# A change to a kernel

A Trainium2 kernel in Tile. Each change is traced through the code before it is run; then its result is given, and at the end why.

## The inputs

From the reference program:

~~~python
kernel_name = 'mk_adaln_attn_ffn_d2_seqx_r4_dc7b98'
~~~

The reference program's inputs, by name, type and shape:

~~~text
x: float32 [2, 1024, 256]
condB_tauraws: float32 [2]
cond_256: float32 [2, 64]
condB_bn2: float32 [2]
cond_1024: float32 [2, 256]
itok_B_0_2: int32 [2]
condB_zX: float32 [2]
condB_zY: float32 [2]
condB_zR: float32 [2]
itok_B_0_7: int32 [2]
L0_cond_tau_ctx: float32 []
L0_cond_Wg: float32 [256, 512]
L0_cond_bg: float32 [256]
L0_cond_Wn1: float32 [64, 256]
L0_cond_bn1: float32 [64]
L0_cond_Wsoma: float32 [256, 256]
L0_cond_bsoma: float32 [256]
L0_cond_Wtemp: float32 [256, 256]
L0_cond_btemp: float32 [256]
L0_cond_Wout: float32 [256, 256]
L0_cond_gamma: float32 [256]
L0_cond_beta: float32 [256]
L0_attn_ln1_w: float32 [256]
L0_attn_ln1_b: float32 [256]
L0_attn_in_proj_w: float32 [1160, 256]
L0_attn_conv_w: float32 [640, 4]
L0_attn_conv_b: float32 [640]
L0_attn_dt_bias: float32 [8]
L0_attn_A_log: float32 [8]
L0_attn_D: float32 [8]
L0_attn_norm_w: float32 [512]
L0_attn_out_proj_w: float32 [256, 512]
L0_attn_ln2_w: float32 [256]
L0_attn_ln2_b: float32 [256]
L0_attn_mlp_w1: float32 [1024, 256]
L0_attn_mlp_b1: float32 [1024]
L0_attn_mlp_w2: float32 [256, 1024]
L0_attn_mlp_b2: float32 [256]
L0_cond2_W1: float32 [256, 64]
L0_cond2_b1: float32 [64]
L0_cond2_v: float32 [64]
L0_ffn_keys: float32 [16, 256]
L0_ffn_w1: float32 [16, 1024, 256]
L0_ffn_b1: float32 [16, 1024]
L0_ffn_w2: float32 [16, 256, 1024]
L0_ffn_b2: float32 [16, 256]
L0_ffn_rw: float32 [16, 256]
L0_ffn_rb: float32 [16]
L1_attn_Wq: float32 [256, 256]
L1_attn_Wk: float32 [256, 256]
L1_attn_Wv: float32 [256, 256]
L1_attn_Wo: float32 [256, 256]
L1_attn_lambda_q1: float32 [32]
L1_attn_lambda_k1: float32 [32]
L1_attn_lambda_q2: float32 [32]
L1_attn_lambda_k2: float32 [32]
L1_attn_gamma: float32 [64]
L1_cond2_weight: float32 [8, 256, 256]
L1_cond2_bias: float32 [8, 256]
L1_ffn_wg: float32 [256, 8]
L1_ffn_w1: float32 [8, 256, 1024]
L1_ffn_b1: float32 [8, 1024]
L1_ffn_w2: float32 [8, 1024, 256]
L1_ffn_b2: float32 [8, 256]
~~~

## The kernel

This version passes the check below. Parts that the changes do not touch are left out, as marked.

~~~python
import math
from contextlib import ExitStack
import numpy as np
import concourse.bacc as bacc
import concourse.bass as bass
import concourse.tile as tile
from concourse import mybir
from concourse.bass_utils import run_bass_kernel_spmd
F32 = mybir.dt.float32
I32 = mybir.dt.int32
AF = mybir.ActivationFunctionType
ALU = mybir.AluOpType
AX = mybir.AxisListType
PSUM = bass.MemoryType.PSUM
DRAM = bass.MemoryType.DRAM
P = 128
B, L, D = 2, 1024, 256
NT = L // P
NH, HP, NS = 8, 64, 64
DI = NH * HP
E0, F0, TOPK = 16, 1024, 4
E1, F1 = 8, 1024
BLK = 256
NB = (B * L * TOPK - E0) // BLK + E0
# ... lines 25 to 27 left out
CAP = int(1.25 * B * L / E1)
AH, HD = 4, 32
LAMBDA_INIT = 0.8 - 0.6 * math.exp(-0.3 * 2)
EPS = 1e-5
W = 276
PACKS = {
# ... lines 34 to 39 left out
    "cols": [("bg", (2,)), ("bn1", (1,)), ("bsoma", (2,)), ("btemp", (2,)), ("Wn2", (2,)), ("blend", (2, 2)),
             ("ln1w", (2,)), ("ln1b", (2,)), ("ln2w", (2,)), ("ln2b", (2,)), ("cw", (4, 4)), ("cb", (4,)),
             ("bcw", (4,)), ("bcb", (1,)), ("normw", (4,)), ("mb1", (8,)), ("c2b1", (1,)), ("v", (1,)),
             ("gam", (1,)), ("gb1", (E1, 8))],
    "rows": [("tau", (3,)), ("bn2", (2,)), ("zX", (2,)), ("zY", (2,)), ("zR", (2,)), ("dtb", (NH,)), ("Alog", (NH,)),
             ("Dh", (NH,)), ("gamma", (D,)), ("beta", (D,)), ("mb2", (D,)), ("rb", (E0,)), ("lq", (2, HD)),
             ("lk", (2, HD))],
# ... lines 47 to 53 stand in the diff
def views(pack, t):
    out, at = {}, 0
    for name, shape in PACKS[pack]:
        n = math.prod(shape)
        v = t[:, at : at + n]
        if len(shape) == 2:
# ... lines 60 to 63 left out
def forward(ctx, tc, a):
    nc = tc.nc
    vec, act, pe, pool = nc.vector, nc.scalar, nc.tensor, nc.gpsimd
    keep = ctx.enter_context(tc.tile_pool(name="keep", bufs=1))
    dram = ctx.enter_context(tc.tile_pool(name="dram", bufs=1, space=DRAM))
    X = []
    def load(name, src, pool_=keep):
# ... lines 71 to 73 left out
    C = load("cols", a["cols"])
    block1 = ExitStack()
    bpool = block1.enter_context(tc.tile_pool(name="xa", bufs=1, side="right"))
    block_i = ExitStack()
    ipool = block_i.enter_context(tc.tile_pool(name="wi", bufs=1, side="right", reuse_waits="tile"))
    block0 = ExitStack()
    wp, ap_, tp = (
        block0.enter_context(tc.tile_pool(name=n, bufs=k, reuse_waits="tile")) for n, k in (("a1", 1), ("a2", 2), ("a3", 2))
    )
    xTs = [ap_.tile([P, 2, L], F32, tag="xT", name="xT") for b in range(B)]
# ... lines 84 to 86 left out
    R = load("rows", a["rows"].partition_broadcast(P))
    WA.update(load("we", a["we"], wp))
    nc.sync.dma_start(out=xTs[1], in_=a["xT"][1])
    K = load("consts", a["consts"])
    ids = keep.tile([P, 4], I32, tag="ids", name="ids")
# ... lines 92 to 94 left out
    WC = load("wc", a["wc"])
    for b in range(B):
        X.append(keep.tile([P, NT, W], F32, tag=f"X{b}", name=f"X{b}"))
    ident, ones = K["ident"], K["ones"]
# ... lines 99 to 105 stand in the diff
    vec.tensor_scalar_add(alpha, alpha, 1.0)
    vec.reciprocal(alpha, alpha)
    bmax = keep.tile([P, 2], F32, tag="bmax", name="bmax")
    bl = keep.tile([P, 2, 2], F32, tag="bl", name="bl")
    vec.tensor_max(bmax, C["blend"][:, :, 0], C["blend"][:, :, 1])
    vec.tensor_sub(bl, C["blend"], bmax.unsqueeze(2).to_broadcast([P, 2, 2]))
# ... lines 112 to 126 left out
    pt = keep.tile([P, 2], F32, tag="pt", name="pt")
# ... lines 128 to 140 left out
    def rstd_of(out, in_, scale=1.0):
        act.activation(out, in_, AF.Sqrt, bias=eps, scale=scale)
        vec.reciprocal(out, out)
    def transposed(dst, src, ps, evac, tag="tr"):
        for g in range(L // 512):
            for k in range(2):
                t = ps.tile([P, 512], F32, tag=tag, name="tr")
                for j in range(4):
                    pe.transpose(t[:, j * P : (j + 1) * P], src[:, 4 * g + j, k * P : (k + 1) * P], ident)
                evac(k, dst[:, k, g * 512 : (g + 1) * 512], t)
    turn = [0]
    def copy(out, in_):
        turn[0] += 1
        (vec.tensor_copy if turn[0] % 2 else act.copy)(out, in_)
    xa = [bpool.tile([P, NT, D], F32, tag=f"xa{b}", name=f"xa{b}") for b in range(B)]
    def normalised(dst, src, tp, b):
        mv = tp.tile([P, NT, 2], F32, tag=f"lmv{b}", name="lmv")
        rs = tp.tile([P, NT], F32, tag=f"lrs{b}", name="lrs")
        mr = tp.tile([P, NT], F32, tag=f"lmr{b}", name="lmr")
# ... lines 160 to 170 left out
    with block0, tc.tile_pool(name="aps", bufs=2, space=PSUM, reuse_waits="tile") as ps:
        soma, ema, gated, mod, h1 = (
            [ap_.tile(shape, F32, tag=t, name=t) for b in range(B)]
            for t, shape in (
                ("soma", [P, 2, L]), ("ema", [P, 2, L]), ("gated", [P, 2, L]), ("mod", [P, 2, L]), ("h1", [NS, L]),
            )
        )
# ... lines 178 to 227 left out
        for b in range(B):
# ... lines 229 to 240 left out
            mv = tp.tile([P, NT, 2], F32, tag=f"mv{b}", name="mv")
            for i in range(NT):
# ... lines 243 to 247 left out
                st = tp.tile([P, 6], F32, tag=f"st{b}", name="st")
# ... lines 249 to 251 left out
            rs = tp.tile([P, NT], F32, tag=f"rs{b}", name="rs")
            rstd_of(rs, mv[:, :, 1])
            for i in range(NT):
                vec.scalar_tensor_tensor(xa[b][:, i], xa[b][:, i], mv[:, i, 0:1], R["gamma"], ALU.subtract, ALU.mult)
                vec.scalar_tensor_tensor(xa[b][:, i], xa[b][:, i], rs[:, i : i + 1], R["beta"], ALU.mult, ALU.add)
            normalised(X[b], xa[b], tp, b)
# ... lines 258 to 275 stand in the diff
                    pe.transpose(t[:, j * P : (j + 1) * P], hn[:, j, k * P : (k + 1) * P], ident)
# ... lines 277 to 282 stand in the diff
    with tc.tile_pool(name="b1", bufs=1, reuse_waits="tile") as bp:
        xs, bc, sz, dt = (
            [bp.tile(shape, F32, tag=f"{t}{b}", name=f"{t}{b}") for b in range(B)]
            for t, shape in (("xs", [P, 4, L + 3]), ("bc", [NS, 2, L]), ("sz", [P, NT, DI]), ("dt", [P, NT, NH]))
        )
        with tc.tile_pool(name="b2", bufs=2, reuse_waits="tile") as cp, tc.tile_pool(
            name="b3", bufs=1, reuse_waits="tile"
        ) as sp_, tc.tile_pool(
            name="bps", bufs=2, space=PSUM, reuse_waits="tile"
# ... lines 292 to 360 left out
        with tc.tile_pool(name="b5", bufs=1, reuse_waits="tile") as sp, tc.tile_pool(
            name="b6", bufs=2, reuse_waits="tile"
        ) as tp, tc.tile_pool(name="bp1", bufs=2, space=PSUM, reuse_waits="tile") as p1, tc.tile_pool(
            name="bp2", bufs=1, space=PSUM, reuse_waits="tile"
        ) as p2:
            av, ecs, esuf, etot = (
# ... lines 367 to 373 stand in the diff
                    p = p2.tile([P, NT, NH], F32, tag="g", name="pg")
                    pe.matmul(p, lhsT=mat, rhs=av[b], start=True, stop=True)
                    act.activation(dst[b], p, AF.Exp)
            S = [None, None]
            for i, b in [(i, b) for i in range(NT) for b in range(B)]:
                tok = slice(i * P, (i + 1) * P)
# ... lines 380 to 383 left out
                pool.tensor_mul(ua, K["U"].unsqueeze(1).to_broadcast([P, NH, P]), per_head(av, P))
# ... lines 385 to 392 left out
                vec.tensor_mul(gm, pg, K["U"])
# ... lines 394 to 418 left out
                    pst = p2.tile([NS, NH, HP], F32, tag="st", name="pst")
# ... lines 420 to 431 left out
                for c in range(4):
                    pe.transpose(pt_[:, c], gy[:, c * P : (c + 1) * P], ident)
                gT = tp.tile([P, 4, P], F32, tag="gT", name="gT")
                act.copy(gT, pt_)
                po = p2.tile([P, D], F32, tag="o", name="po")
# ... lines 437 to 451 stand in the diff
    def over_e(t, shape):
        return t.unsqueeze(2).to_broadcast(shape)
    route = ExitStack()
    rp = route.enter_context(tc.tile_pool(name="r1", bufs=1, reuse_waits="tile"))
    def r_(name, shape=full):
        return rp.tile(shape, F32, tag=name, name=name)
# ... lines 458 to 468 stand in the diff
            for f in range(8):
                p = ps.tile([P, 512], F32, tag="mm", name="mm")
                for k in range(2):
                    pe.matmul(
                        p, lhsT=WB["m1"][:, k, f * P : (f + 1) * P], rhs=h2[:, k, g * 512 : (g + 1) * 512],
                        start=k == 0, stop=k == 1,
                    )
                act.activation(hh[:, f], p, AF.Gelu, bias=C["mb1"][:, f : f + 1])
            for j in range(4):
# ... lines 478 to 484 stand in the diff
    def pooling(b, cp, ps):
        xT = cp.tile([P, 2, L], F32, tag="xT", name="xT")
        for g in range(2):
# ... lines 488 to 495 left out
        for g in range(2):
            cols = slice(g * 512, (g + 1) * 512)
# ... lines 498 to 523 left out
        mx = pre
# ... lines 525 to 529 left out
        vec.tensor_sub(dm, K["U"], ident)
# ... lines 531 to 536 left out
        act.activation(ET, ET, AF.Exp, scale=-1.0)
        vec.tensor_mul(ET, ET, dm.unsqueeze(1).to_broadcast([P, NT, P]))
        NF = 2 * NT
        wide = [P, NT, NF]
# ... lines 541 to 546 left out
        act.activation(wf, wf, AF.Exp, scale=-1.0)
# ... lines 548 to 557 left out
        act.activation(fT, fT, AF.Exp, scale=-1.0)
# ... lines 559 to 561 left out
        vec.tensor_scalar(cnt, K["jp1"], is0[:, b : b + 1], None, ALU.mult)
# ... lines 563 to 565 left out
        DX = D + 1 + E0
        pl = cp.tile([P, NT, DX], F32, tag="xT", name="pl")
# ... lines 568 to 572 left out
        for j in range(NT):
# ... lines 574 to 578 left out
            vec.reciprocal(r, r)
            vec.tensor_scalar(pl[:, j], p, r, None, ALU.mult)
            junk = cp.tile([P, D], F32, tag=f"junk{j % 2}", name="junk")
# ... lines 582 to 591 stand in the diff
        vec.tensor_add(lg_, lg_, rowb.unsqueeze(1).to_broadcast(half))
        for n in range(b * NT, (b + 1) * NT):
            vec.max(m8[:, n], lg[:, n])
        thr = over_e(m8[:, mine, TOPK - 1], half)
        vec.tensor_tensor(gt_, lg_, thr, ALU.is_gt)
        vec.tensor_tensor(eq_, lg_, thr, ALU.is_equal)
# ... lines 598 to 607 left out
    def weights_of(b):
        mine = slice(b * NT, (b + 1) * NT)
        wt_, ngt_ = wt[:, mine], ngt[:, mine]
        vec.tensor_sub(wt_, lg[:, mine], over_e(m8[:, mine, 0], half))
        act.activation(wt_, wt_, AF.Exp)
        vec.tensor_mul(wt_, wt_, gt[:, mine])
# ... lines 614 to 622 stand in the diff
    whose = [rp.tile([P, n, E0], F32, tag=f"whose{s}", name=f"whose{s}") for s, n in enumerate(widths)]
    fcut = rp.tile([P, E0], F32, tag="fcut", name="fcut")
    def slots(s, cp, ps):
        T, nb = (NT, N)[s], widths[s]
        shape = [P, T, E0]
        def c_(name, shape_):
            return cp.tile(shape_, F32, tag=name, name=name)
        def bank(shape_):
            n = math.prod(shape_[1:])
            t = ps.tile([P, 512], F32, tag="mm", name="mm")[: shape_[0], :n]
            return t.rearrange("p (a b) -> p a b", a=shape_[1]) if len(shape_) == 3 else t
        place, tot, run = c_("place", shape), c_("tot", [P, E0, T]), c_("run", [P, E0, T])
        ptot = bank(shape)
        pe.matmul(ptot, lhsT=ones, rhs=gt[:, :T], start=True, stop=True)
        pcum = bank(shape)
        pe.matmul(pcum, lhsT=K["U"], rhs=gt[:, :T], start=True, stop=True)
# ... lines 639 to 673 left out
        si, hi_i, lo_i = (cp.tile([P, TOPK, T], I32, tag=t, name=t) for t in ("si", "hi_i", "lo_i"))
        hi, lo_ = c_("hi", [P, TOPK, T]), c_("lo_", [P, TOPK, T])
# ... lines 676 to 685 left out
        pinv = bank([2 * nb, P])
        wide = [P, NT, 2 * nb]
# ... lines 688 to 690 left out
                hot = cp.tile(wide, F32, tag=f"hot{k % 2}", name="hot")
                vec.tensor_tensor(
                    hot, K["half"][:, : 2 * nb].unsqueeze(1).to_broadcast(wide), over_e(hi[:, k, tiles], wide),
# ... lines 694 to 696 left out
                    at_ = cp.tile([P, P], F32, tag=f"at{n % 8}", name="at_")
# ... lines 698 to 720 left out
        inv = c_("inv", [2 * nb, P])
        vec.tensor_copy(inv, pinv)
        pinv = bank([P, 2 * nb])
        pe.transpose(pinv, inv, ident[: 2 * nb, : 2 * nb])
        none = c_("none", [P, 2 * nb])
        vec.tensor_scalar(none, pinv, 0.0, K["pad"], ALU.is_equal, ALU.mult)
        vec.scalar_tensor_tensor(idx[s], pinv, 1.0, none, ALU.subtract, ALU.add)
    with tc.tile_pool(name="cs", bufs=3, space=PSUM, reuse_waits="tile") as cs:
        with ExitStack() as c0:
            cp0 = c0.enter_context(tc.tile_pool(name="c0", bufs=1, reuse_waits="tile"))
# ... lines 731 to 750 stand in the diff
                with tc.tile_pool(name="d1", bufs=1, reuse_waits="tile") as cp:
                    slots(0, cp, cs)
                mlp(1, tp, ps, h2[1])
        block1.close()
        late = ctx.enter_context(tc.tile_pool(name="late", bufs=1, side="right", reuse_waits="tile"))
        block2 = ExitStack()
        wpool = block2.enter_context(tc.tile_pool(name="dw", bufs=3, side="right", reuse_waits="tile"))
        tp = block2.enter_context(tc.tile_pool(name="d3", bufs=2, reuse_waits="tile"))
        with tc.tile_pool(name="c1", bufs=1, reuse_waits="tile") as cp:
            pooling(1, cp, cs)
            with tc.tile_pool(name="d2", bufs=1, reuse_waits="tile") as cp:
                slots(1, cp, cs)
        with tc.tile_pool(name="fps", bufs=2, space=PSUM, reuse_waits="tile") as ps:
            got = {}
            def fetch(q):
# ... lines 766 to 768 left out
                nc.sync.dma_start(out=w, in_=a["f0w"][bass.ds(e, 1)].rearrange("o p c -> p (o c)"))
                b2 = tp.tile([P, D], F32, tag="b2", name="b2", bufs=3)
                nc.sync.dma_start(
                    out=b2, in_=a["f0b2"][bass.ds(e, 1), :].rearrange("o c -> (o c)").partition_broadcast(P)
                )
# ... lines 774 to 780 stand in the diff
            def turned(q):
                gx = got[q][2]
                t = ps.tile([P, 2, BLK], F32, tag="t", name="t", bufs=1)
# ... lines 784 to 789 left out
            def block(q, follow, after):
                s, j = q
                w, b2, gx, gT = got.pop(q)
# ... lines 793 to 835 left out
                        vec.tensor_scalar(lin[b], K["lap"], R["zX"][:, b : b + 1], None, ALU.mult)
# ... lines 837 to 846 left out
        for b in range(B):
            for g in range(2):
                rows = slice(b * L + g * 512, b * L + (g + 1) * 512)
                nc.sync.dma_start(
                    out=X[b][:, 4 * g : 4 * g + 4, 0:D], in_=acc[rows, :].rearrange("(i p) c -> p i c", p=P)
                )
        block2.close()
# ... lines 854 to 859 stand in the diff
        name="fs", bufs=2, space=PSUM, reuse_waits="tile"
    ) as p_s, tc.tile_pool(name="ft", bufs=1, space=PSUM, reuse_waits="tile") as p_t, tc.tile_pool(
# ... lines 862 to 874 stand in the diff
            return p_m.tile([P, 512], F32, tag="mm", name="mm")
        def project(b):
            yp = up_.tile([P, 2, L + 2], F32, tag="yp", name="yp")
            du = up_.tile([P, 2, L], F32, tag="du", name="du")
# ... lines 879 to 889 left out
                t1 = up_.tile([P, L], F32, tag="t1", name="t1").rearrange("p (k q) -> p k q", k=2)
# ... lines 891 to 925 left out
        def normed(b, g):
            cols = slice(g * 512, (g + 1) * 512)
            sq = up_.tile([P, L], F32, tag="t1", name="sq").rearrange("p (c q) -> p c q", c=2)
# ... lines 929 to 949 left out
            rT = up_.tile([AH, 512], F32, tag="rT", name="rT")
# ... lines 951 to 957 left out
            for i in range(4):
                p = bank()
                for k in range(2):
                    pe.matmul(
                        p[:, :D], lhsT=an[:, k, i * P : (i + 1) * P], rhs=wo[:, k], start=k == 0, stop=k == 1
                    )
# ... lines 964 to 969 stand in the diff
        def queries(s):
            b, g, c, i = steps[s]
# ... lines 972 to 1021 left out
        def summed(s):
# ... lines 1023 to 1031 left out
            copy(aT[b][:, c, g * 512 : (g + 1) * 512], po)
        fill = []
        for _ in project(0):
# ... lines 1035 to 1041 stand in the diff
                    next(fill[0])
                    return
                except StopIteration:
                    fill.pop(0)
        def close(s):
            b, g, c, i = steps[s]
            differences(s)
            turned(s, 0)
            turned(s, 1)
            if i % 4 == 3:
# ... lines 1052 to 1057 stand in the diff
        for s, (b, g, c, i) in enumerate(steps):
            softmax(s, 0)
            scores(s, 2)
# ... lines 1061 to 1067 left out
                    queries(s + 1)
                scores(s + 1, 0)
            softmax(s, 3)
# ... lines 1071 to 1076 stand in the diff
    def expert_weights(wp, e, w1, w2):
        t1 = wp.tile([P, 2, 1024], F32, tag="w1", name="w1")
        t2 = wp.tile([P, 8, D], F32, tag="w2", name="w2")
# ... lines 1080 to 1197 stand in the diff
            def fetch(e):
                gx = tp.tile([P, HALVES, 2 * D], F32, tag="gx", name="gx", bufs=3)
                for s, n in parts:
                    pool.indirect_dma_start(
                        out=gx[:n, s], out_offset=None, in_=ytab,
# ... lines 1203 to 1207 left out
            def turned(e):
                gx, b2 = got[e]
# ... lines 1210 to 1246 left out
def by_rows(w):
    return np.ascontiguousarray(w.reshape(-1, P, *w.shape[1:]).swapaxes(0, 1))
# ... lines 1249 to 1257 left out
def constants():
    i, j = np.arange(P)[:, None], np.arange(P)[None, :]
    t8 = np.arange(NT)
    lap = np.zeros((D, D), np.float32)
    for c in range(D):
        lap[c, c] -= 2
# ... lines 1264 to 1282 stand in the diff
        "half": np.tile(np.arange(2 * NB).astype(f), (P, 1)), "pad": (B * L + 1 + i).astype(f),
    }
def arrays(v):
# ... lines 1286 to 1293 left out
    return {
# ... lines 1295 to 1325 left out
        "f0w": np.ascontiguousarray(np.concatenate([
            f0["w1"].reshape(E0, F0, 2, P).transpose(0, 3, 2, 1).reshape(E0, P, 2 * F0),
            f0["w2"].reshape(E0, D, 8, P).transpose(0, 3, 2, 1).reshape(E0, P, 8 * D),
            f0["b1"].reshape(E0, 8, P).swapaxes(1, 2),
        ], 2)),
        "f1w1": np.ascontiguousarray(f1["w1"].reshape(E1, 2, P, F1).swapaxes(1, 2)),
        "f1w2": np.ascontiguousarray(f1["w2"].reshape(E1, 8, P, D).swapaxes(1, 2)),
# ... lines 1333 to 1338 stand in the diff
    given = {f"in_{k}": x for k, x in arrays(inputs).items()}
    aps = {
        k[3:]: nc.dram_tensor(k, x.shape, mybir.dt.from_np(x.dtype), kind="ExternalInput").ap()
        for k, x in given.items()
    }
    aps["out"] = nc.dram_tensor("out", (B, L, D), F32, kind="ExternalOutput").ap()
# ... lines 1345 to 1348 left out
~~~

## The check

Each version is built for the chip and then run in the instruction-level simulator with its race detector on. The run must end, and the outputs must be finite and agree with the reference within bounds. A version can fail by a data race, a semaphore race, a deadlock, NaN or inf, wrong values, a read of memory that it has not written, or a refusal by the build. The simulator fills memory that was never written with NaN and refuses most reads of bytes that still belong to an earlier tile. Tile gives a tile its slot at its first write; tiles of one tag take their slots in the order in which the code first writes them, while other ready work may be reordered; a deadlock over slots is found when the kernel is built. The race detector takes semaphore waits and drains, with what follows from them, as order. Queue order serves between TensorE's matmuls and transposes, except in the row-tile case below; on another engine it does not order a compute instruction's write after an earlier compute instruction's read, whatever the distance. It also counts as data races, when nothing orders them, two engines on one PSUM bank and 32-partition quadrant, reads included; two matmuls from different row tiles of one tiling mode into one bank and quadrant; and two Pool instructions in which different Q7 cores both read or both write the same 16 partitions, the cores being counted from each operand's start partition. A wait on an engine's compute instruction covers its earlier compute instructions. Most reads of SBUF or PSUM bytes last written under another tensor's name are refused, padding included.

## Change 1, to the kernel above

~~~diff
--- before.py
+++ after.py
@@ -47,7 +47,7 @@
     "consts": [("ident", (P,)), ("U", (P,)), ("SL", (P,)), ("ones", (P,)), ("jp1", (NT,)), ("smj", (NT,)),
                ("r16", (NT * E0,)), ("tid1", (B * NT,)), ("m256", (B * L // BLK,)), ("jrow", (NB,)), ("lane", (P,)),
                ("half", (2 * NB,)), ("wm", (NT * 2 * NT,)), ("own", (2, NT)), ("pad", (1,))],
-    "late": [("neg", (P,)), ("lap", (2, D)), ("r8", (P,)), ("rt", (P,)), ("eoff", (P,)), ("qsel", (4,)), ("hcol", (2,)), ("hsel", (2, P))],
+    "late": [("lap", (2, D)), ("r8", (NT * E1,)), ("e3", (E1,)), ("qsel", (4,)), ("hcol", (2,)), ("hsel", (2, P))],
 }
 def width(pack):
     return sum(math.prod(s) for _, s in PACKS[pack])
@@ -99,7 +99,7 @@
     eps = keep.tile([P, 1], F32, tag="eps", name="eps")
     vec.memset(eps, EPS)
     ytab = dram.tile([B * L + P, 2 * D], F32, tag="ytab", name="ytab")
-    prow = dram.tile([B * L + P, D + E0], F32, tag="prow", name="prow")
+    prow = [dram.tile([B * L + P, D + E0], F32, tag=f"prow{s}", name=f"prow{s}") for s in range(2)]
     acc = dram.tile([B * L + P, D], F32, tag="acc", name="acc")
     alpha = keep.tile([P, 3], F32, tag="alpha", name="alpha")
     act.activation(alpha, R["tau"], AF.Exp)
@@ -258,18 +258,23 @@
             if b == 0:
                 transposed(hT0, X[0], ps, to_hT, tag="mm0")
     def layernorm_T(dst, src, w, bias, tp, ps):
-        mv = tp.tile([P, NT, 2], F32, tag="mv", name="mv")
-        rs = tp.tile([P, NT], F32, tag="rs", name="rs")
+        mv = keep.tile([P, NT, 2], F32, tag="mv", name="mv", bufs=2)
+        rs = keep.tile([P, NT], F32, tag="rs", name="rs", bufs=2)
         for i in range(NT):
-            st = tp.tile([P, 6], F32, tag="st", name="st")
+            st = keep.tile([P, 6], F32, tag="st", name="st", bufs=2)
             vec.bn_stats(st, src[:, i])
             vec.bn_aggr(mv[:, i], st)
         rstd_of(rs, mv[:, :, 1])
+        mr = keep.tile([P, NT], F32, tag="mr", name="mr", bufs=2)
+        vec.scalar_tensor_tensor(mr, mv[:, :, 0], -1.0, rs, ALU.mult, ALU.mult)
         for g in range(L // 512):
             hn = tp.tile([P, 4, D], F32, tag="hn", name="hn")
             for j in range(4):
                 i = 4 * g + j
-                vec.tensor_scalar(hn[:, j], src[:, i], mv[:, i, 0:1], rs[:, i : i + 1], ALU.subtract, ALU.mult)
+                if j % 2:
+                    vec.tensor_scalar(hn[:, j], src[:, i], mv[:, i, 0:1], rs[:, i : i + 1], ALU.subtract, ALU.mult)
+                else:
+                    act.activation(hn[:, j], src[:, i], AF.Identity, bias=mr[:, i : i + 1], scale=rs[:, i : i + 1])
             for k in range(2):
                 t = ps.tile([P, 512], F32, tag="tr", name="tr")
                 for j in range(4):
@@ -277,6 +282,7 @@
                 vec.tensor_scalar(
                     dst[:, k, g * 512 : (g + 1) * 512], t, w[:, k : k + 1], bias[:, k : k + 1], ALU.mult, ALU.add
                 )
+    ss = [keep.tile([P, NT], F32, tag=f"ss{b}", name=f"ss{b}") for b in range(B)]
     wo2 = WB["outp"]
     for c in range(4):
         vec.tensor_scalar(wo2[:, c], wo2[:, c], C["normw"][:, c : c + 1], None, ALU.mult)
@@ -367,7 +373,6 @@
                 [sp.tile([P, NT, NH], F32, tag=f"{t}{b}", name=f"{t}{b}") for b in range(B)]
                 for t in ("av", "ecs", "esuf", "etot")
             )
-            ss = [sp.tile([P, NT], F32, tag=f"ss{b}", name=f"ss{b}") for b in range(B)]
             for b in range(B):
                 vec.tensor_mul(av[b], dt[b], negA.unsqueeze(1).to_broadcast([P, NT, NH]))
                 for dst, mat in ((ecs, K["U"]), (esuf, K["SL"]), (etot, ones)):
@@ -437,15 +442,6 @@
                 for c in range(4):
                     pe.matmul(po, lhsT=gT[:, c], rhs=wo2[:, c], start=c == 0, stop=c == 3)
                 copy(X[b][:, i, 0:D], po)
-            for b in range(B):
-                rs = sp.tile([P, NT], F32, tag=f"rs{b}", name="rs")
-                rstd_of(rs, ss[b], 1.0 / DI)
-                for i in range(NT):
-                    vec.scalar_tensor_tensor(
-                        xa[b][:, i], X[b][:, i, 0:D], rs[:, i : i + 1], xa[b][:, i], ALU.mult, ALU.add
-                    )
-                nc.sync.dma_start(out=X[b][:, :, 0:D], in_=a["x"][b].rearrange("(i p) c -> p i c", p=P))
-                pool.memset(X[b][:, :, D:W], 1.0)
     N = B * NT
     full, half = [P, N, E0], [P, NT, E0]
     flat = "p n e -> p (n e)"
@@ -458,11 +454,6 @@
     gt, wt, rank, lg, eq = (r_(t) for t in ("gt", "wt", "rank", "lg", "eq"))
     xsq, ngt, m8 = r_("xsq", [P, N]), r_("ngt", [P, N]), r_("m8", [P, N, 8])
     kr, ksq, rowb = r_("kr", [P, 2, E0]), r_("ksq", [P, 2, E0]), r_("rowb", [P, E0])
-    vec.scalar_tensor_tensor(kr, WC["keys"], 2.0, WC["rw"], ALU.mult, ALU.add)
-    vec.tensor_mul(ksq, WC["keys"], WC["keys"])
-    wk = r_("wk", [P, 2, NS + E0])
-    vec.tensor_copy(wk[:, :, :NS], WC["W1"])
-    vec.tensor_copy(wk[:, :, NS:], kr)
     def mlp(b, tp, ps, h2):
         for g in range(2):
             hh = tp.tile([P, 8, 512], F32, tag="hh", name="hh")
@@ -478,7 +469,10 @@
                 p = ps.tile([P, D], F32, tag="tr", name="o")
                 for f in range(8):
                     pe.matmul(p, lhsT=hh[:, f, j * P : (j + 1) * P], rhs=WB["m2"][:, f], start=f == 0, stop=f == 7)
-                vec.tensor_add(X[b][:, 4 * g + j, 0:D], X[b][:, 4 * g + j, 0:D], p)
+                x, y = X[b][:, 4 * g + j, 0:D], xa[b][:, 4 * g + j]
+                vec.tensor_add(y, y, p)
+                vec.tensor_add(x, x, R["mb2"])
+                vec.tensor_add(x, x, y)
         nc.sync.dma_start(
             out=acc[b * L : (b + 1) * L, :].rearrange("(i p) c -> p i c", p=P), in_=X[b][:, :, 0:D]
         )
@@ -582,10 +576,11 @@
             n = b * NT + j
             act.activation(junk, pl[:, j, 0:D], AF.Square, accum_out=xsq[:, n : n + 1])
         for q in range(2):
-            nc.sync.dma_start(
-                out=prow[b * L + q * 512 : b * L + (q + 1) * 512, 0:D].rearrange("(i p) c -> p i c", p=P),
-                in_=pl[:, 4 * q : 4 * q + 4, 0:D],
-            )
+            for t in prow[b:]:
+                nc.sync.dma_start(
+                    out=t[b * L + q * 512 : b * L + (q + 1) * 512, 0:D].rearrange("(i p) c -> p i c", p=P),
+                    in_=pl[:, 4 * q : 4 * q + 4, 0:D],
+                )
         mine = slice(b * NT, (b + 1) * NT)
         lg_, gt_, eq_, rank_, wt_, ngt_ = lg[:, mine], gt[:, mine], eq[:, mine], rank[:, mine], wt[:, mine], ngt[:, mine]
         vec.tensor_sub(lg_, pl[:, :, D + 1 :], over_e(xsq[:, mine], half))
@@ -614,9 +609,8 @@
         vec.tensor_reduce(ngt_, wt_, AX.X, ALU.add)
         vec.reciprocal(ngt_, ngt_)
         vec.tensor_mul(wt_, wt_, over_e(ngt_, half))
-        nc.sync.dma_start(
-            out=prow[b * L : (b + 1) * L, D:].rearrange("(i p) c -> p i c", p=P), in_=wt_
-        )
+        for t in prow[b:]:
+            nc.sync.dma_start(out=t[b * L : (b + 1) * L, D:].rearrange("(i p) c -> p i c", p=P), in_=wt_)
     widths = [NB1, NB]
     exi = [rp.tile([P, n + 1], I32, tag=f"exi{s}", name=f"exi{s}") for s, n in enumerate(widths)]
     idx = [rp.tile([P, 2 * n], I32, tag=f"idx{s}", name=f"idx{s}") for s, n in enumerate(widths)]
@@ -731,20 +725,34 @@
             with tc.tile_pool(name="m1", bufs=2, side="right", reuse_waits="tile") as tp, tc.tile_pool(
                 name="mps", bufs=2, space=PSUM, reuse_waits="tile"
             ) as ps:
+                h2 = [tp.tile([P, 2, L], F32, tag=f"h2{b}", name="h2", bufs=1) for b in range(B)]
+                for b in range(B):
+                    rs = keep.tile([P, NT], F32, tag="rms", name="rs", bufs=2)
+                    rstd_of(rs, ss[b], 1.0 / DI)
+                    for i in range(NT):
+                        vec.scalar_tensor_tensor(
+                            xa[b][:, i], X[b][:, i, 0:D], rs[:, i : i + 1], xa[b][:, i], ALU.mult, ALU.add
+                        )
+                    nc.sync.dma_start(out=X[b][:, :, 0:D], in_=a["x"][b].rearrange("(i p) c -> p i c", p=P))
+                    layernorm_T(h2[b], xa[b], C["ln2w"], C["ln2b"], tp, ps)
+                for b in range(B):
+                    pool.memset(X[b][:, :, D:W], 1.0)
+                vec.scalar_tensor_tensor(kr, WC["keys"], 2.0, WC["rw"], ALU.mult, ALU.add)
+                vec.tensor_mul(ksq, WC["keys"], WC["keys"])
+                wk = r_("wk", [P, 2, NS + E0])
+                vec.tensor_copy(wk[:, :, :NS], WC["W1"])
+                vec.tensor_copy(wk[:, :, NS:], kr)
                 p = ps.tile([P, 512], F32, tag="mm", name="mm")
                 for k in range(2):
                     pe.matmul(p[:, :E0], lhsT=ones, rhs=ksq[:, k], start=k == 0, stop=k == 1)
                 vec.tensor_sub(rowb, R["rb"], p[:, :E0])
-                h2 = [tp.tile([P, 2, L], F32, tag=f"h2{b}", name="h2", bufs=1) for b in range(B)]
-                for b in range(B):
-                    layernorm_T(h2[b], xa[b], C["ln2w"], C["ln2b"], tp, ps)
-                for b in range(B):
-                    x, wide = X[b][:, :, 0:D], [P, NT, D]
-                    vec.tensor_add(x, x, xa[b])
-                    vec.tensor_add(x, x, R["mb2"].unsqueeze(1).to_broadcast(wide))
                 zero = tp.tile([P, 4 * D], F32, tag="zero", name="zero", bufs=1)
                 pool.memset(zero, 0.0)
-                for t in (prow, ytab, acc):
+                nc.sync.dma_start(
+                    out=prow[0][L : B * L, :].rearrange("(i p) c -> p i c", p=P),
+                    in_=zero[:, : D + E0].unsqueeze(1).to_broadcast([P, NT, D + E0]),
+                )
+                for t in (*prow, ytab, acc):
                     nc.sync.dma_start(out=t[B * L :, :], in_=zero[:, : t.shape[1]])
                 mlp(0, tp, ps, h2[0])
                 pooling(0, cp0, cs)
@@ -774,7 +782,7 @@
                 gx = tp.tile([P, 2, D + E0], F32, tag="gx", name="gx", bufs=4)
                 for h in range(2):
                     pool.indirect_dma_start(
-                        out=gx[:, h], out_offset=None, in_=prow,
+                        out=gx[:, h], out_offset=None, in_=prow[s],
                         in_offset=bass.IndirectOffsetOnAxis(ap=idx[s][:, 2 * j + h : 2 * j + h + 1], axis=0),
                     )
                 got[q] = w, b2, gx
@@ -854,6 +862,17 @@
     route.close()
     gam = keep.tile([P, 1], F32, tag="gam", name="gam")
     vec.tensor_scalar_mul(gam, C["gam"], 1.0 - LAMBDA_INIT)
+    HALVES = 3
+    SL2 = HALVES * E1
+    keep_ = ctx.enter_context(tc.tile_pool(name="e0", bufs=1, reuse_waits="tile"))
+    rT_ = [keep_.tile([P, 2, L], F32, tag=f"rT{b}", name=f"rT{b}") for b in range(B)]
+    gl = keep_.tile([P, B * NT, E1], F32, tag="gl", name="gl")
+    wsg = [keep_.tile([P, 2, E1], F32, tag=f"wsg{b}", name="wsg") for b in range(B)]
+    bsg = [keep_.tile([P, E1], F32, tag=f"bsg{b}", name="bsg") for b in range(B)]
+    before = keep_.tile([P, E1], F32, tag="before", name="before")
+    inv = keep_.tile([SL2, 2 * P], F32, tag="inv", name="inv")
+    idx2 = keep_.tile([P, SL2], I32, tag="idx2", name="idx2")
+    gws = keep_.tile([P, SL2], F32, tag="gws", name="gws")
     with tc.tile_pool(name="e1", bufs=1, reuse_waits="tile") as cp, tc.tile_pool(
         name="e2", bufs=2, reuse_waits="tile"
     ) as tp, tc.tile_pool(name="e3", bufs=1, reuse_waits="tile") as up_, tc.tile_pool(
@@ -862,13 +881,14 @@
         name="fm", bufs=2, space=PSUM, reuse_waits="tile"
     ) as p_m:
         qT, kT, vv, l0 = (
-            [cp.tile(shape, F32, tag=f"{t}{b}", name=f"{t}{b}") for b in range(B)]
+            [rT_["kq".index(t[0])] if b == 0 and t in ("kT", "qT") else cp.tile(shape, F32, tag=f"{t}{b}", name=f"{t}{b}") for b in range(B)]
             for t, shape in (("qT", [P, 2, L]), ("kT", [P, 2, L]), ("vv", [P, NT, 2, 3, 2 * HD]), ("l0", [P, NT, AH]))
         )
         aT = qT
         zneg = cp.tile([P, L], F32, tag="zneg", name="zneg")
         pool.memset(zneg[:, : L - P], 0.0)
-        pool.tensor_copy(zneg[:, L - P :], K["neg"])
+        pool.tensor_sub(zneg[:, L - P :], K["U"], ident)
+        pool.tensor_scalar(zneg[:, L - P :], zneg[:, L - P :], -1e30, None, ALU.mult)
         for b in range(B):
             pool.memset(vv[b][:, :, :, 1], 0.0)
         def bank():
@@ -964,6 +984,138 @@
                 vec.tensor_add(X[b][:, 4 * g + i, 0:D], X[b][:, 4 * g + i, 0:D], p[:, :D])
                 if i % 2:
                     yield
+        def gate_weights(b):
+            sid = nc.sync.value_load(ids[0:1, 2 + b : 3 + b], min_val=0, max_val=7)
+            wt_ = up_.tile([P, L], F32, tag="t1", name="wt_")[:, : 2 * D].rearrange("p (k c) -> p k c", k=2)
+            bc_ = keep_.tile([P, 2], F32, tag="bc", name="bc_", bufs=2)
+            nc.sync.dma_start(out=wt_, in_=a["swT"][bass.ds(sid, 1)].rearrange("o p k c -> p (o k) c"))
+            nc.sync.dma_start(out=bc_, in_=a["sbc"][bass.ds(sid, 1)].rearrange("o p k -> p (o k)"))
+            yield
+            p = bank()
+            for m in range(2):
+                for k in range(2):
+                    pe.matmul(
+                        p[:, m * E1 : (m + 1) * E1], lhsT=wt_[:, k, m * P : (m + 1) * P], rhs=WC["wg"][:, k],
+                        start=k == 0, stop=k == 1,
+                    )
+            vec.tensor_copy(wsg[b], p[:, : 2 * E1].rearrange("p (m e) -> p m e", m=2))
+            wide = up_.tile([P, L], F32, tag="t1", name="wide")[:, : 2 * P].rearrange("p (k c) -> p k c", k=2)
+            p = bank()
+            for k in range(2):
+                vec.tensor_scalar(wide[:, k], ones, bc_[:, k : k + 1], None, ALU.mult)
+                pe.matmul(p[:, :E1], lhsT=wide[:, k], rhs=WC["wg"][:, k], start=k == 0, stop=k == 1)
+            vec.tensor_copy(bsg[b], p[:, :E1])
+            yield
+        def logits(b, g):
+            cols = slice(g * 512, (g + 1) * 512)
+            for k in range(2):
+                t = bank()
+                for j in range(4):
+                    pe.transpose(t[:, j * P : (j + 1) * P], X[b][:, 4 * g + j, k * P : (k + 1) * P], ident)
+                copy(rT_[b][:, k, cols], t)
+            yield
+            p = bank()
+            for k in range(2):
+                pe.matmul(p[:E1], lhsT=wsg[b][:, k], rhs=rT_[b][:, k, cols], start=k == 0, stop=k == 1)
+            lgT = up_.tile([E1, 512], F32, tag="rT", name="lgT")
+            copy(lgT, p[:E1])
+            p = bank()
+            for j in range(4):
+                pe.transpose(p[:, j * E1 : (j + 1) * E1], lgT[:, j * P : (j + 1) * P], ident[:E1, :E1])
+            vec.tensor_add(
+                gl[:, b * NT + 4 * g : b * NT + 4 * g + 4], p[:, : 4 * E1].rearrange("p (i e) -> p i e", i=4),
+                bsg[b].unsqueeze(1).to_broadcast([P, 4, E1]),
+            )
+            if g == 1:
+                rows = slice(b * L, (b + 1) * L)
+                nc.sync.dma_start(out=a["out"][b].rearrange("(i p) c -> p i c", p=P), in_=X[b][:, :, 0:D])
+                nc.sync.dma_start(out=ytab[rows, D:].rearrange("(i p) c -> p i c", p=P), in_=X[b][:, :, 0:D])
+            yield
+        def gates(b):
+            scr, at0 = up_.tile([P, 2, L + 2], F32, tag="yp", name="scr").rearrange("p k q -> p (k q)"), [0]
+            def part(*shape):
+                n = math.prod(shape)
+                t = scr[:, at0[0] : at0[0] + n]
+                at0[0] += n
+                return t if len(shape) == 1 else t.rearrange("p (a b) -> p a b", a=shape[0])
+            def over(t, n=E1):
+                return t.unsqueeze(2).to_broadcast([P, NT, n])
+            mx, sm, s3, c1, h_, lo_, hi, ov, place = (part(NT) for _ in range(9))
+            eq, rank, cum, tmp = (part(NT, E1) for _ in range(4))
+            tot, run = (part(E1, NT) for _ in range(2))
+            one = part(NT, SL2)
+            hot = [part(NT, SL2) for _ in range(2)]
+            g_ = gl[:, b * NT : (b + 1) * NT]
+            flat = "p n e -> p (n e)"
+            vec.tensor_reduce(mx, g_, AX.X, ALU.max)
+            vec.tensor_sub(g_, g_, over(mx))
+            act.activation(g_, g_, AF.Exp)
+            vec.tensor_reduce(sm, g_, AX.X, ALU.add)
+            vec.reciprocal(sm, sm)
+            vec.tensor_mul(g_, g_, over(sm))
+            vec.tensor_tensor(eq, g_, over(sm), ALU.is_equal)
+            vec.tensor_tensor_scan(
+                rank.rearrange(flat), K["r8"], eq.rearrange(flat), 0.0, ALU.mult, ALU.add
+            )
+            vec.scalar_tensor_tensor(
+                eq.rearrange(flat), rank.rearrange(flat), 1.5, eq.rearrange(flat), ALU.is_lt, ALU.mult
+            )
+            yield
+            p = bank()
+            ptot = p[:, : NT * E1].rearrange("p (n e) -> p n e", n=NT)
+            pcum = p[:, NT * E1 : 2 * NT * E1].rearrange("p (n e) -> p n e", n=NT)
+            pe.matmul(ptot, lhsT=ones, rhs=eq, start=True, stop=True)
+            pe.matmul(pcum, lhsT=K["U"], rhs=eq, start=True, stop=True)
+            vec.tensor_mul(tmp, eq, K["e3"].unsqueeze(1).to_broadcast([P, NT, E1]))
+            vec.tensor_reduce(s3, tmp, AX.X, ALU.add)
+            vec.tensor_copy(tot, ptot.rearrange("p n e -> p e n"))
+            vec.tensor_tensor_scan(run.rearrange(flat), K["r8"], tot.rearrange(flat), 0.0, ALU.mult, ALU.add)
+            if b == 0:
+                vec.tensor_copy(before, run[:, :, NT - 1])
+            vec.scalar_tensor_tensor(run, run, 1.0, tot, ALU.subtract, ALU.subtract)
+            if b == 1:
+                vec.tensor_add(run, run, before.unsqueeze(2).to_broadcast([P, E1, NT]))
+            vec.tensor_add(cum, pcum, run.rearrange("p e n -> p n e"))
+            vec.tensor_mul(cum, cum, eq)
+            vec.tensor_reduce(place, cum, AX.X, ALU.add)
+            yield
+            vec.tensor_scalar(c1, place, P - 0.5, None, ALU.is_gt)
+            vec.scalar_tensor_tensor(h_, place, 2 * P - 0.5, c1, ALU.is_gt, ALU.add)
+            vec.tensor_scalar(ov, place, CAP - 0.5, 2.0 * SL2, ALU.is_gt, ALU.mult)
+            vec.tensor_add(s3, s3, ov)
+            vec.tensor_add(hi, h_, s3)
+            vec.scalar_tensor_tensor(lo_, h_, -float(P), place, ALU.mult, ALU.add)
+            vec.tensor_tensor(one, K["half"][:, :SL2].unsqueeze(1).to_broadcast([P, NT, SL2]), over(hi, SL2), ALU.is_equal)
+            at_ = up_.tile([P, L], F32, tag="t1", name="at_").rearrange("p (n j) -> p n j", n=NT)
+            vec.tensor_mul(hot[0], one, over(K["tid1"][:, b * NT : (b + 1) * NT], SL2))
+            for q in range(2):
+                four = slice(4 * q, 4 * q + 4)
+                shape = [P, 4, P]
+                vec.tensor_tensor(
+                    at_[:, four], K["lane"].unsqueeze(1).to_broadcast(shape), lo_[:, four].unsqueeze(2).to_broadcast(shape),
+                    ALU.is_equal,
+                )
+                if q == 0:
+                    vec.tensor_mul(hot[1], one, over(sm, SL2))
+            yield
+            p = bank()
+            for v in range(2):
+                for n in range(NT):
+                    pe.matmul(
+                        p[:SL2, v * P : (v + 1) * P], lhsT=hot[v][:, n], rhs=at_[:, n], start=n == 0, stop=n == NT - 1
+                    )
+            if b == 0:
+                vec.tensor_copy(inv, p[:SL2, : 2 * P])
+            else:
+                vec.tensor_add(inv, inv, p[:SL2, : 2 * P])
+                p = bank()
+                for v in range(2):
+                    pe.transpose(p[:, v * SL2 : (v + 1) * SL2], inv[:, v * P : (v + 1) * P], ident[:SL2, :SL2])
+                none = part(SL2)
+                vec.tensor_scalar(none, p[:, :SL2], 0.0, K["pad"], ALU.is_equal, ALU.mult)
+                vec.scalar_tensor_tensor(idx2, p[:, :SL2], 1.0, none, ALU.subtract, ALU.add)
+                vec.tensor_copy(gws, p[:, SL2 : 2 * SL2])
+            yield
         steps = [(b, g, c, i) for b in range(B) for g in range(NT // 4) for c in range(2) for i in range(4 * g, 4 * g + 4)]
         PAIRS = [(0, 0), (0, 1), (1, 0), (1, 1)]
         qz, dT, ss, es, rs = {}, {}, {}, {}, {}
@@ -1035,7 +1187,7 @@
             pass
         wo = cp.tile([P, 2, D], F32, tag="wo", name="wo")
         vec.tensor_scalar(wo, WC["Wo"], gam, None, ALU.mult)
-        fill.append(project(1))
+        fill += [project(1), *(gate_weights(b) for b in range(B))]
         def go_on():
             while fill:
                 try:
@@ -1052,6 +1204,12 @@
                 summed(s)
                 if c == 1:
                     fill.append(normed(b, g))
+                    if b == 0 and g == 1:
+                        fill.extend([logits(0, 0), logits(0, 1), gates(0)])
+                    elif b == 1:
+                        fill.append(logits(1, g))
+                        if g == 1:
+                            fill.append(gates(1))
         queries(0)
         scores(0, 0)
         scores(0, 1)
@@ -1071,6 +1229,8 @@
             if s + 1 < len(steps):
                 scores(s + 1, 1)
             go_on()
+            if s > 13:
+                go_on()
         close(len(steps) - 1)
         while fill:
             go_on()
@@ -1080,118 +1240,34 @@
         nc.sync.dma_start(out=t1, in_=w1[e])
         nc.sync.dma_start(out=t2, in_=w2[e])
         return t1, t2
-    with tc.tile_pool(name="h1", bufs=1) as cp, tc.tile_pool(name="h2", bufs=2) as tp, tc.tile_pool(
-        name="hw", bufs=3
+    with tc.tile_pool(name="h1", bufs=2, reuse_waits="tile") as up_, tc.tile_pool(name="h2", bufs=2, reuse_waits="tile") as tp, tc.tile_pool(
+        name="hw", bufs=3, reuse_waits="tile"
     ) as wpool:
-        N = B * NT
-        HALVES = 3
-        full, flat = [P, N, E1], "p n e -> p (n e)"
-        def over_e(t):
-            return t.unsqueeze(2).to_broadcast(full)
-        def c_(name, shape=full):
-            return cp.tile(shape, F32, tag=name, name=name)
-        idx2 = cp.tile([P, HALVES * E1], I32, tag="idx2", name="idx2")
-        gws = c_("gws", [P, HALVES * E1])
-        with tc.tile_pool(name="i1", bufs=2) as up_, tc.tile_pool(name="i2", bufs=1) as ip, tc.tile_pool(
-            name="ips", bufs=2, space=PSUM
-        ) as ps:
-            pg = ps.tile([P, N, E1], F32, tag="pg", name="pg", bufs=1)
+        with tc.tile_pool(name="ips", bufs=3, space=PSUM, reuse_waits="tile") as ps:
+            given = []
             for b in range(B):
-                rows = slice(b * L, (b + 1) * L)
                 sid = nc.sync.value_load(ids[0:1, 2 + b : 3 + b], min_val=0, max_val=7)
                 ws = up_.tile([P, 2, D], F32, tag="ws", name="ws")
-                brow = up_.tile([P, D], F32, tag="brow", name="brow")
+                brow = up_.tile([1, D], F32, tag="brow", name="brow")
                 nc.sync.dma_start(out=ws, in_=a["sw"][bass.ds(sid, 1)].rearrange("o p k c -> p (o k) c"))
-                nc.sync.dma_start(out=brow, in_=a["sb"][bass.ds(sid, 1), :].rearrange("o c -> (o c)").partition_broadcast(P))
-                nc.sync.dma_start(out=a["out"][b].rearrange("(i p) c -> p i c", p=P), in_=X[b][:, :, 0:D])
-                nc.sync.dma_start(out=ytab[rows, D:].rearrange("(i p) c -> p i c", p=P), in_=X[b][:, :, 0:D])
-                if b == 0:
-                    ew = {e: expert_weights(wpool, e, a["f1w1"], a["f1w2"]) for e in range(2)}
-                xT = up_.tile([P, 2, L], F32, tag="xT", name="xT")
-                transposed(xT, X[b], ps, lambda k, o, t: copy(o, t))
-                yN = up_.tile([P, NT, D], F32, tag="yN", name="yN")
-                for i in range(NT):
-                    p = ps.tile([P, D], F32, tag="o", name="o")
-                    for k in range(2):
-                        pe.matmul(p, lhsT=xT[:, k, i * P : (i + 1) * P], rhs=ws[:, k], start=k == 0, stop=k == 1)
-                    vec.tensor_add(yN[:, i], p, brow)
+                nc.sync.dma_start(out=brow, in_=a["sb"][bass.ds(sid, 1), :])
+                given.append((ws, brow))
+            ew = {e: expert_weights(wpool, e, a["f1w1"], a["f1w2"]) for e in range(2)}
+            for b in range(B):
+                ws, brow = given[b]
                 for q in range(2):
+                    yN = up_.tile([P, 4, D], F32, tag="yN", name="yN", bufs=3)
+                    for j in range(4):
+                        i = 4 * q + j
+                        p = ps.tile([P, D], F32, tag="o", name="o")
+                        for k in range(2):
+                            pe.matmul(p, lhsT=rT_[b][:, k, i * P : (i + 1) * P], rhs=ws[:, k], start=k == 0, stop=False)
+                        pe.matmul(p, lhsT=ones[0:1, :], rhs=brow, start=False, stop=True)
+                        act.copy(yN[:, j], p)
                     nc.sync.dma_start(
                         out=ytab[b * L + q * 512 : b * L + (q + 1) * 512, 0:D].rearrange("(i p) c -> p i c", p=P),
-                        in_=yN[:, 4 * q : 4 * q + 4],
-                    )
-                yT = up_.tile([P, 2, L], F32, tag="xT", name="yT")
-                transposed(yT, yN, ps, lambda k, o, t: copy(o, t))
-                lgT = up_.tile([E1, L], F32, tag="lgT", name="lgT")
-                for g in range(2):
-                    p = ps.tile([P, 512], F32, tag="o", name="o")
-                    for k in range(2):
-                        pe.matmul(
-                            p[:E1], lhsT=WC["wg"][:, k], rhs=yT[:, k, g * 512 : (g + 1) * 512], start=k == 0, stop=k == 1
-                        )
-                    copy(lgT[:, g * 512 : (g + 1) * 512], p[:E1])
-                for i in range(NT):
-                    pe.transpose(pg[:, b * NT + i], lgT[:, i * P : (i + 1) * P], ident[:E1, :E1])
-            gl, mx, sm, gmax = (ip.tile(s, F32, tag=t, name=t) for t, s in (("gl", full), ("mx", [P, N]), ("sm", [P, N]), ("gmax", [P, N])))
-            vec.tensor_copy(gl, pg)
-            vec.tensor_reduce(mx, gl, AX.X, ALU.max)
-            vec.tensor_sub(gl, gl, over_e(mx))
-            act.activation(gl, gl, AF.Exp)
-            vec.tensor_reduce(sm, gl, AX.X, ALU.add)
-            vec.reciprocal(sm, sm)
-            vec.tensor_mul(gl, gl, over_e(sm))
-            vec.tensor_reduce(gmax, gl, AX.X, ALU.max)
-            eq, rank, cum, tmp = (ip.tile(full, F32, tag=t, name=t) for t in ("eq", "rank", "cum", "tmp"))
-            vec.tensor_tensor(eq, gl, over_e(gmax), ALU.is_equal)
-            vec.tensor_tensor_scan(rank.rearrange(flat), K["r8"], eq.rearrange(flat), 0.0, ALU.mult, ALU.add)
-            vec.scalar_tensor_tensor(
-                eq.rearrange(flat), rank.rearrange(flat), 1.5, eq.rearrange(flat), ALU.is_lt, ALU.mult
-            )
-            ptot = ps.tile([P, N, E1], F32, tag="pt", name="ptot", bufs=1)
-            pe.matmul(ptot, lhsT=ones, rhs=eq, start=True, stop=True)
-            pcum = ps.tile([P, N, E1], F32, tag="pcum", name="pcum", bufs=1)
-            pe.matmul(pcum, lhsT=K["U"], rhs=eq, start=True, stop=True)
-            tot, run = (ip.tile([P, E1, N], F32, tag=t, name=t) for t in ("tot", "run"))
-            vec.tensor_copy(tot, ptot.rearrange("p n e -> p e n"))
-            vec.tensor_tensor_scan(run.rearrange(flat), K["rt"], tot.rearrange(flat), 0.0, ALU.mult, ALU.add)
-            vec.tensor_sub(run, run, tot)
-            vec.tensor_add(cum, pcum, run.rearrange("p e n -> p n e"))
-            place, sl, kp = (ip.tile([P, N], F32, tag=t, name=t) for t in ("place", "sl", "kp"))
-            vec.tensor_mul(tmp, cum, eq)
-            vec.tensor_reduce(place, tmp, AX.X, ALU.add)
-            vec.tensor_scalar(kp, place, CAP + 0.5, None, ALU.is_lt)
-            vec.tensor_add(cum.rearrange(flat), cum.rearrange(flat), K["eoff"])
-            vec.tensor_mul(tmp, cum, eq)
-            vec.tensor_reduce(sl, tmp, AX.X, ALU.add)
-            vec.tensor_scalar(place, kp, -1.0, float(-HALVES * E1 * P), ALU.add, ALU.mult)
-            vec.tensor_mul(sl, sl, kp)
-            vec.tensor_add(sl, sl, place)
-            si, hi_i, lo_i = (ip.tile([P, N], I32, tag=t, name=t) for t in ("si", "hi_i", "lo_i"))
-            hi, lo_ = (ip.tile([P, N], F32, tag=t, name=t) for t in ("hi", "lo_"))
-            vec.tensor_copy(si, sl)
-            vec.tensor_scalar(hi_i, si, 7, None, ALU.logical_shift_right)
-            vec.tensor_scalar(lo_i, si, P - 1, None, ALU.bitwise_and)
-            vec.tensor_copy(hi, hi_i)
-            vec.tensor_copy(lo_, lo_i)
-            wide, lanes = [P, N, HALVES * E1], [P, N, P]
-            hot = ip.tile([P, N, 2, HALVES * E1], F32, tag="hot", name="hot")
-            one = ip.tile(wide, F32, tag="one", name="one")
-            at_ = ip.tile(lanes, F32, tag="at_", name="at_")
-            def wider(t, shape):
-                return t.unsqueeze(2).to_broadcast(shape)
-            vec.tensor_tensor(
-                one, K["half"][:, : HALVES * E1].unsqueeze(1).to_broadcast(wide), wider(hi, wide), ALU.is_equal
-            )
-            pool.tensor_mul(hot[:, :, 0], one, wider(K["tid1"], wide))
-            pool.tensor_mul(hot[:, :, 1], one, wider(gmax, wide))
-            vec.tensor_tensor(at_, K["lane"].unsqueeze(1).to_broadcast(lanes), wider(lo_, lanes), ALU.is_equal)
-            pinv = ps.tile([P, 2, HALVES * E1], F32, tag="pt", name="pinv", bufs=1)
-            for n in range(N):
-                pe.matmul(pinv, lhsT=at_[:, n], rhs=hot[:, n], start=n == 0, stop=n == N - 1)
-            none = ip.tile([P, HALVES * E1], F32, tag="none", name="none")
-            vec.tensor_scalar(none, pinv[:, 0], 0.0, K["pad"], ALU.is_equal, ALU.mult)
-            vec.scalar_tensor_tensor(idx2, pinv[:, 0], 1.0, none, ALU.subtract, ALU.add)
-            vec.tensor_copy(gws, pinv[:, 1])
+                        in_=yN,
+                    )
         with tc.tile_pool(name="jps", bufs=2, space=PSUM) as ps:
             parts = [(s, min(P, CAP - s * P)) for s in range(HALVES)]
             got = {}
@@ -1264,19 +1340,17 @@
         lap[c - 1 if c > 0 else 1, c] += 1
         lap[c + 1 if c < D - 1 else D - 2, c] += 1
     tok = np.arange(NT)[None, :] * P + i
-    row = np.arange(B * NT * E1)
     f = np.float32
     return {
         "ident": (i == j).astype(f), "U": (i <= j).astype(f), "SL": (i > j).astype(f), "ones": np.ones((P, P), f),
-        "neg": np.where(j > i, f(-1e30), f(0)), "lap": by_rows(lap), "jp1": (tok + 1).astype(f),
+        "lap": by_rows(lap), "jp1": (tok + 1).astype(f),
         "wm": np.tile(np.concatenate([t8[:, None] < t8, t8[:, None] > t8], 1).astype(f).ravel(), (P, 1)),
         "own": (i[:, :, None] == NT * np.arange(2)[None, :, None] + t8).astype(f),
         "smj": (L - tok).astype(f), "r16": np.tile((np.arange(NT * E0) % E0 != 0).astype(f), (P, 1)),
-        "r8": np.tile((row % E1 != 0).astype(f), (P, 1)), "rt": np.tile((row % (B * NT) != 0).astype(f), (P, 1)),
+        "r8": np.tile((np.arange(NT * E1) % E1 != 0).astype(f), (P, 1)), "e3": np.tile((3 * np.arange(E1)).astype(f), (P, 1)),
         "qsel": (i // HD == np.arange(4)) * f(HD**-0.5),
         "hcol": (i // (2 * HD) == np.arange(2)).astype(f),
         "hsel": (2 * np.arange(2)[None, :, None] + j[:, None] // (2 * HD) == i[:, :, None]).astype(f),
-        "eoff": np.tile((row % E1 * 3 * P - 1).astype(f), (P, 1)),
         "tid1": (np.arange(B * NT)[None, :] * P + i + 1).astype(f),
         "m256": np.tile((np.arange(B * L // BLK) * BLK).astype(f), (P, 1)),
         "jrow": np.tile(np.arange(NB).astype(f), (P, 1)), "lane": np.tile(np.arange(P).astype(f), (P, 1)),
@@ -1333,6 +1407,8 @@
         "f1b2": np.ascontiguousarray(f1["b2"]),
         "sw": np.ascontiguousarray(v["L1_cond2_weight"].reshape(8, D, 2, P).transpose(0, 3, 2, 1)),
         "sb": np.ascontiguousarray(v["L1_cond2_bias"]),
+        "swT": np.ascontiguousarray(v["L1_cond2_weight"].reshape(8, 2, P, D).swapaxes(1, 2)),
+        "sbc": np.ascontiguousarray(v["L1_cond2_bias"].reshape(8, 2, P).swapaxes(1, 2)),
     }
 def kernel(**inputs):
     nc = bacc.Bacc("TRN2", target_bir_lowering=False, num_devices=1)
~~~

### Trace

1. Hunks in order.
   - "late" pack: loses `neg`, `rt`, `eoff`; `r8` becomes 64 wide; `e3` is 8 wide.
   - `prow` becomes two DRAM tiles.
   - `layernorm_T`: `mv`, `rs`, `st`, `mr` in `keep` with bufs=2; even rows go to ScalarE.
   - `ss` goes to `keep`; the RMS residual, X reload, memset and `kr`/`ksq`/`wk` go into the m1 block.
   - `mlp`: adds into `xa`, then `mb2`, then into X.
   - `pooling`/`weights_of` write `prow[b:]`; `fetch` reads `prow[s]`.
   - New pool e0 holds `rT_` (also kT0/qT0), `gl`, `wsg`, `bsg`, `before`, `inv`, `idx2`, `gws` and, from `gate_weights`, `bc_`.
   - `zneg` comes from U and ident.
   - New generators `gate_weights`, `logits`, `gates`; new entries in `fill`.
   - Tail: only yN is computed; `up_` is now pool h1.
   - Host: `swT`, `sbc`.

2. Constants. The old `neg` is -1e30 where j>i. `U - ident` is 1 exactly where i<j, and the multiply by -1e30 gives the same matrix (with -0 elsewhere). Both Pool operations take SBUF operands from partition 0, so each core stays on its own partitions. `r8` resets every 8 of 64. Rank is laid out [8 tiles, 8 experts] and `run` [8 experts, 8 tiles]; both have period 8, so one constant serves both scans.

3. `prow`. With b=0, `prow[0:]` writes rows 0..1023 of both tiles; with b=1, `prow[1:]` writes rows 1024..2047 of the second only. Can `fetch` with s=0 read unwritten rows? `slots(0)` uses `gt[:, :T]` with T=8, so tokens lie in 0..1023, or at the pad value from 2048. Pad rows come from `for t in (*prow, ytab, acc)`, and rows 1024..2047 of `prow[0]` are zeroed as well. That source is `zero[:, :272]` broadcast to [128, 8, 272], matching the destination; a DMA source may repeat.

4. `layernorm_T` and its inputs. `mr = mv*(-1)*rs`, so `rs*x + mr` equals (x-mean)*rs. Scale and bias are [P,1] operands, which ScalarE takes. `ss` is now created before the b blocks, and is read in m1 before `qz, dT, ss, es, rs = {}, ...` rebinds the name. The X reload follows the residual reads of X in the code, so the WAR edge is tracked. `layernorm_T(h2[b], xa[b])` runs for both batches before `mlp` changes `xa`.

5. `mlp`. `y = xa + p`, `x = x + mb2 + y` is the same sum as before. Each row block is visited once per batch, since 4g+j covers 0..7, so `mb2` is added once. `memset(X[b][:, :, D:W], 1.0)` and `wk` precede `pooling(0)`. `block1.close()` comes after `mlp(1)`, the last user of `xa`.

6. Aliasing of kT0 and qT0. `"kq".index("k")` is 0, so kT[0]=`rT_[0]`, while qT[0]=aT[0]=`rT_[1]`. Could `logits(0, .)` overwrite keys still needed? It is appended only when the step with b=0, g=1, c=1, i=7 closes; all b=0 scores have been emitted by then. Could `logits(1, .)` overwrite aT[0] before `normed(0, 1)` reads it? `go_on` advances `fill[0]` until it ends, and `normed(0,1)` is queued ahead of `logits(0,..)`, `gates(0)`, `normed(1,0)`, `logits(1,0)`. The reads come first in the code, and Tile adds the waits.

7. Shared tags in `up_`. `wt_`, `wide` and `at_` take `t1`; `scr` takes `yp`; `lgT` takes `rT`. Can two generators hold one tag at once? The list is drained front first, `project(1)` leading, so `project`'s `yp` is finished before `gates` opens `scr`. Inside `gate_weights`, `wide` is first written after the last `wt_` matmul. `normed(0,0)` now runs later, but its aT columns are not overwritten in between. No slot cycle appears.

8. Gate algebra. `swT[e,p,k,in] = W[k*128+p, in]`; lhsT `wt_[:, k, m*P:...]` contracts over output channels, giving W^T·wg with input channel m*128+p on partitions. That is what `logits` multiplies against `rT_[b][:, k, cols]`. `sbc` has output channel on partitions, so `bsg` is bias·wg on every partition. The groups m=0 and m=1 share a bank, but m=0 is complete before the second `start`; clearing bits does not clear data, as the Trainium skill's PSUM page states.

9. `gates`. After Exp the maximum is exp(0)=1 and becomes 1*sm, so comparison with `sm` selects it; `rank < 1.5` breaks ties. `run - 1 - tot + pcum` is the zero-based place, and `before` carries batch 0's inclusive totals, copied before `run` is reduced. Places 0, 127, 128, 255, 256, 319: halves 0, 0, 1, 1, 2, 2; lanes 0, 127, 0, 127, 0, 63. CAP is 320; place 320 adds 48, beyond the 24 columns, and is dropped. `hi = 3e + half` is the previous slot numbering.

10. Shapes. `scr` holds 2*1026=2052 elements. The parts take 72+256+128+192+384+24=1056. lhsT [128,24] and rhs [128,128] give [24,128] at columns 0 and 128, so `inv` [24,256] is fully written. The transposes give two [128,24] blocks: `idx2` and `gws`. `ptot` and `pcum` sit in one tile, so Tile orders the VectorE reads against TensorE in that bank.

11. `logits`. It reads X rows 4g..4g+3 after `normed(b, g)`. For g=1 both halves are done, so the `out` and `ytab` DMAs carry final rows. `lgT` is [8,512], transposed with `ident[:E1,:E1]`.

12. Tail. `rT_[0]` and `rT_[1]` now hold X transposed, in the pool that outlives the attention block. Each p gets two K=128 matmuls, then `ones[0:1]` by `brow` with K=1. Is that a row-tile conflict? The hazard is different row tiles of one tiling mode; every K=1 matmul starts at partition 0, and the full-array matmuls share no mode with a second row tile. `ytab` columns 0:D are written in row blocks before the gathers. `HALVES` is still defined; lines 1210 to 1246 are left out.

13. Space. Moving 16 KiB of kT0/qT0 from e1 to e0 is neutral; about 2 KiB is new there, while "late" loses 440 words, about 1.7 KiB. `keep` grows by well under 1 KiB. The total cannot be formed from the printed lines.

14. Weighing. No certain fault was found. The riskiest access is `logits` writing into kT[0]/aT[0]; the append after `normed(b, g)` and the front-first drain close it. Residual doubts are space, the K=1 accumulation, and a near-tie gate changed by the reassociated product. The forecast is that the version passes.

Verdict before the run: it passes the check (chance of passing: 78 in 100).

### Result

The version passed the check.

## Why change 1 passed

A near version was refused by the build:

~~~text
AssertionError: tensor_copy partition size mismatch: AP[0] has 4 partitions, AP[1] has 8 partitions
  line 1233, in forward: go_on()
  line 1194, in go_on: next(fill[0])
  line 1021, in logits: copy(lgT, p[:E1])
  line 154, in copy: (vec.tensor_copy if turn[0] % 2 else act.copy)(out, in_)
~~~

From that version to this one:

~~~diff
--- before.py
+++ after.py
@@ -1018,5 +1018,5 @@
             for k in range(2):
                 pe.matmul(p[:E1], lhsT=wsg[b][:, k], rhs=rT_[b][:, k, cols], start=k == 0, stop=k == 1)
-            lgT = up_.tile([AH, 512], F32, tag="rT", name="lgT")
+            lgT = up_.tile([E1, 512], F32, tag="rT", name="lgT")
             copy(lgT, p[:E1])
             p = bank()
~~~

The easiest place to break was the new `logits` generator in hunk 15. `lgT` borrows tag "rT" from `normed`, whose tile is `up_.tile([AH, 512], ...)` with AH = 4, while the gate matmul writes `p[:E1]`, E1 = 8 partitions.

The line that keeps it right is `lgT = up_.tile([E1, 512], F32, tag="rT", name="lgT")`. In the near version that one line said `AH`. `copy(lgT, p[:E1])` then gave `tensor_copy` 4 against 8 partitions, and the build stopped with "AP[0] has 4 partitions, AP[1] has 8 partitions". The rule, equal partition counts in a copy, comes from the message. Sharing the tag does not force one shape: the shared slots are sized to the largest tile.

The other delicate place is storage: kT[0] is `rT_[0]` and aT[0] is `rT_[1]` (hunk 14). Hunk 17 appends `logits(0, ...)` after `normed(b, g)`, and `logits(1, g)` later still. `next(fill[0])` drains the front first, so `normed(0, 1)` reads aT[0] before `logits(1, 0)` writes it. A swapped order is not run.

On a chip. No chip run of this version is shown, and a pass in the simulator leaves that open.

The trace in hindsight. The forecast was right. Step 11 decides the place the near version broke, giving `lgT` as [8,512], but it does not set that count against AH = 4 of `normed`'s tile of the same tag or against `p[:E1]`. Steps 6 and 7 close the reuse of `rT_` and of the `up_` tags by the queue order. Recounted: 1056 of 2052 elements in `scr`, 492 words new in e0, 440 words saved in "late". The pass settles the doubt over space, and those over the K=1 accumulation and near ties in the simulator only. Step 13 could form no total; steps 6 and 12 rest partly on left-out lines.

To carry over. When new code borrows a tile tag from a helper of another shape, check that its own tile's partition count matches the operand copied into it, and that the queue of generators finishes the earlier user first.
